# A change to a kernel

A Trainium2 kernel in raw Bass. Each change is traced through the code before it is run; then its result is given, and at the end why.

## The reference

~~~python
import numpy as np
import jax
import jax.numpy as jnp
def _softmax(x, axis=-1):
    return jax.nn.softmax(x, axis=axis)
def _gelu(x):
    return jax.nn.gelu(x, approximate=True)
def _silu(x):
    return jax.nn.silu(x)
def _sigmoid(x):
    return jax.nn.sigmoid(x)
def _layernorm(x, axis=-1, eps=1e-05):
    m = jnp.mean(x, axis=axis, keepdims=True)
    v = jnp.var(x, axis=axis, keepdims=True)
    return (x - m) / jnp.sqrt(v + eps)
def _scatter_add(tgt, idx, src, axis=0):
    return tgt.at[idx].add(src)
def _segment_sum(src, seg, n):
    return jax.ops.segment_sum(src, seg, n)
kernel_name = 'mk_sandwich_d1_jaxref_r8_21cedd'
def setup_inputs(seed: int=0):
    np.random.seed(seed)
    _w = jnp.asarray
    def _L0_attn_setup():
        import jax, jax.numpy as jnp
        import numpy as np
        B, S, H_DIM = (2, 256, 256)
        N_HEADS, D_HEAD = (16, 128)
        key = jax.random.key(seed)
        k1, k2, k3 = jax.random.split(key, 3)
        x = jax.random.normal(k1, (B, S, H_DIM), dtype=jnp.float32)
        w_qkv = jax.random.normal(k2, (H_DIM, 3 * N_HEADS * D_HEAD), dtype=jnp.float32) * 0.02
        w_o = jax.random.normal(k3, (N_HEADS * D_HEAD, H_DIM), dtype=jnp.float32) * 0.02
        return {'x': x, 'w_qkv': w_qkv, 'w_o': w_o}
    _L0_attn_in = _L0_attn_setup()
    def _L0_ffn_setup():
        import jax, jax.numpy as jnp
        import numpy as np
        EPS = 1e-08
        def _bit_quant(w):
            scale = jnp.maximum(jnp.mean(jnp.abs(w)), EPS)
            w_ternary = jnp.clip(jnp.round(w / scale), -1.0, 1.0)
            return w + jax.lax.stop_gradient(w_ternary - w)
        key = jax.random.key(seed)
        k = jax.random.split(key, 5)
        emb, dff = (256, 1024)
        B, S = (4, 256)
        x = jax.random.normal(k[0], (B, S, emb), dtype=jnp.float32)
        w1 = jax.random.normal(k[1], (dff, emb), dtype=jnp.float32) * 0.02
        b1 = jax.random.normal(k[2], (dff,), dtype=jnp.float32) * 0.02
        w2 = jax.random.normal(k[3], (emb, dff), dtype=jnp.float32) * 0.02
        b2 = jax.random.normal(k[4], (emb,), dtype=jnp.float32) * 0.02
        return {'x': x, 'w1': w1, 'b1': b1, 'w2': w2, 'b2': b2}
    _L0_ffn_in = _L0_ffn_setup()
    _d = {'L0_attn_x': _L0_attn_in['x'], 'L0_attn_w_qkv': _L0_attn_in['w_qkv'], 'L0_attn_w_o': _L0_attn_in['w_o'], 'L0_ffn_w1': _L0_ffn_in['w1'], 'L0_ffn_b1': _L0_ffn_in['b1'], 'L0_ffn_w2': _L0_ffn_in['w2'], 'L0_ffn_b2': _L0_ffn_in['b2']}
    _x0 = _d['L0_attn_x']
    _d['L0_attn_x'] = jax.random.normal(jax.random.fold_in(jax.random.key(seed), 1), (1, 2048, 256), dtype=_x0.dtype)
    del _x0
    return _d
def reference(L0_attn_x, L0_attn_w_qkv, L0_attn_w_o, L0_ffn_w1, L0_ffn_b1, L0_ffn_w2, L0_ffn_b2):
    def _L0_attn_ref(x, w_qkv, w_o):
        import jax, jax.numpy as jnp
        import numpy as np
        B, S, H_DIM = (2, 256, 256)
        N_HEADS, D_HEAD = (16, 128)
        b, s, _ = x.shape
        qkv = jnp.einsum('bsh,hf->bsf', x, w_qkv)
        qkv = qkv.reshape(b, s, 3, N_HEADS, D_HEAD)
        q, k, v = (qkv[:, :, 0], qkv[:, :, 1], qkv[:, :, 2])
        q = q.transpose(0, 2, 1, 3)
        k = k.transpose(0, 2, 1, 3)
        v = v.transpose(0, 2, 1, 3)
        scores = jnp.einsum('bhqd,bhkd->bhqk', q, k) / jnp.sqrt(jnp.float32(D_HEAD))
        probs = jax.nn.softmax(scores, axis=-1)
        values = jnp.einsum('bhqk,bhkd->bhkd', probs, v)
        values = values.transpose(0, 2, 1, 3).reshape(b, s, N_HEADS * D_HEAD)
        out = jnp.einsum('bsf,fh->bsh', values, w_o)
        return out
    def _L0_ffn_ref(x, w1, b1, w2, b2):
        import jax, jax.numpy as jnp
        import numpy as np
        EPS = 1e-08
        def _bit_quant(w):
            scale = jnp.maximum(jnp.mean(jnp.abs(w)), EPS)
            w_ternary = jnp.clip(jnp.round(w / scale), -1.0, 1.0)
            return w + jax.lax.stop_gradient(w_ternary - w)
        w1q = _bit_quant(w1)
        w2q = _bit_quant(w2)
        h = jnp.einsum('bsd,fd->bsf', x, w1q) + b1
        h = jax.nn.gelu(h, approximate=False)
        return jnp.einsum('bsf,df->bsd', h, w2q) + b2
    x = L0_attn_x
    x = x + _layernorm(_L0_attn_ref(_layernorm(x, axis=-1), L0_attn_w_qkv, L0_attn_w_o), axis=-1)
    x = x + _layernorm(_L0_ffn_ref(_layernorm(x, axis=-1), L0_ffn_w1, L0_ffn_b1, L0_ffn_w2, L0_ffn_b2), axis=-1)
    return x
_drawn_inputs = setup_inputs
def setup_inputs(seed=0):
    import zlib
    import numpy as np
    out = dict(_drawn_inputs(seed))
    spreads = {}
    factors = {'L0_ffn_b1': 64.0, 'L0_ffn_b2': 64.0}
    for name, (base, spread) in spreads.items():
        noise = np.random.default_rng([zlib.crc32(name.encode()), seed]).standard_normal(out[name].shape)
        drawn = base * np.exp(spread * noise) if base else spread * noise
        out[name] = jnp.asarray(drawn.astype(out[name].dtype))
    for name, factor in factors.items():
        out[name] = (out[name] * factor).astype(out[name].dtype)
    return out
~~~

## The kernel

This version passes the check below.

~~~python
from contextlib import ExitStack
import concourse.bass as bass
from concourse import mybir
F32 = mybir.dt.float32
F32R = mybir.dt.float32r
ALU = mybir.AluOpType
ACT = mybir.ActivationFunctionType
AX_X = mybir.AxisListType.X
P = 128
BANK = 512
LN_EPS = 1e-5
QUANT_EPS = 1e-8
def need(eng, sem, count):
    if isinstance(count, int) and count <= 0:
        return
    eng.wait_ge(sem, count)
def sandwich_block(nc, x_in, wqk_in, wv_in, wo_in, w1_in, b1_in, w2_in, b2_in, out):
    TOKENS, HID = x_in.shape
    HEADS, _, HC, D = wv_in.shape
    DFF = w1_in.shape[2]
    TILES = TOKENS // P
    UNITS = TILES
    BANKS = TOKENS // BANK
    FT = DFF // P
    LAST = HEADS - 1
    SCALE = float(D) ** -0.5
    assert D == P and HID == HC * P and UNITS == 4 * BANKS and BANKS == 4 and HEADS % 2 == 0
    YS = TILES // 2
    XB = 4
    BT = TILES // XB
    FFN_PIECES = HC * DFF // BANK
    CHUNK = 2 * P
    CHUNKS = TOKENS // CHUNK
    with ExitStack() as ctx:
        def sb(name, shape, dt=F32):
            return ctx.enter_context(nc.sbuf_tensor(name, shape, dt))
        def sem(name):
            return ctx.enter_context(nc.semaphore(name))
        xt_hi = sb("xt_hi", [P, HC, TOKENS], F32R)
        xt_lo = sb("xt_lo", [P, HC, TOKENS], F32R)
        k_hi = sb("k_hi", [P, 2, TOKENS], F32R)
        k_lo = sb("k_lo", [P, 2, TOKENS], F32R)
        q_hi = sb("q_hi", [P, 2, BANK], F32R)
        q_lo = sb("q_lo", [P, 2, BANK], F32R)
        v_hi = sb("v_hi", [P, 2, BANK], F32R)
        v_lo = sb("v_lo", [P, 2, BANK], F32R)
        probs = sb("probs", [P, 2, TOKENS])
        acc = sb("acc", [P, TILES, HID])
        wqk_hi = sb("wqk_hi", [P, 2, HC, 2 * D], F32R)
        wqk_lo = sb("wqk_lo", [P, 2, HC, 2 * D], F32R)
        wqk_raw = sb("wqk_raw", [P, HC, 2 * D])
        wv_hi = sb("wv_hi", [P, 2, HC, D], F32R)
        wv_lo = sb("wv_lo", [P, 2, HC, D], F32R)
        wv_raw = sb("wv_raw", [P, HC, D])
        wo_hi = sb("wo_hi", [P, 2, HID], F32R)
        wo_lo = sb("wo_lo", [P, 2, HID], F32R)
        wo_raw = sb("wo_raw", [P, HID])
        w2_hi = sb("w2_hi", [P, FT, HID], F32R)
        w2_lo = sb("w2_lo", [P, FT, HID], F32R)
        hid_hi = sb("hid_hi", [P, 2, FT, CHUNK], F32R)
        hid_lo = sb("hid_lo", [P, 2, FT, CHUNK], F32R)
        c_row = sb("c_row", [P, BANK])
        c_col = sb("c_col", [P, BANKS, BANKS])
        tmp = sb("tmp", [P, 2, BANK])
        ffn_raw = sb("ffn_raw", [P, 2, BANK])
        x_stage = sb("x_stage", [P, BT, HID])
        ident = sb("ident", [P, P])
        ones = sb("ones", [P, P])
        b1 = sb("b1", [P, FT])
        b2 = sb("b2", [P, HID])
        qmax = sb("qmax", [P, 2, BANKS])
        negmax = sb("negmax", [P, 2])
        rowsum = sb("rowsum", [P, 2, BANKS])
        total = sb("total", [P, 2])
        rinv = sb("rinv", [P, 2])
        stats = sb("stats", [P, BT, 6])
        mv = sb("mv", [P, TILES, 2])
        var_eps = sb("var_eps", [P, TILES])
        rstd = sb("rstd", [P, TILES])
        neg_half = sb("neg_half", [P, BT])
        abs_piece = sb("abs_piece", [P, 2 * FFN_PIECES])
        scale = sb("scale", [P, 2])
        abs_sum = sb("abs_sum", [P, 2])
        half_scale = sb("half_scale", [P, 2])
        neg_half_scale = sb("neg_half_scale", [P, 2])
        xn = probs[:, :, :].rearrange("p a (t d) -> p (a t) d", d=HID)
        w1_hi = k_hi[:, 0, :].rearrange("p (c f) -> p c f", c=HC)
        w1_lo = k_lo[:, 0, :].rearrange("p (c f) -> p c f", c=HC)
        hidden = probs
        ps_s = ctx.enter_context(nc.psum_tensor("ps_s", [P, BANKS, BANK], F32))
        ps_c = ctx.enter_context(nc.psum_tensor("ps_c", [P, BANK], F32))
        ps_x = ctx.enter_context(nc.psum_tensor("ps_x", [P, 3, BANK], F32))
        X_VALUES, X_QUERIES, X_KEYS = 0, 1, 2
        ps_f = [ps_x[:, X_KEYS, :], ps_c[:, :]]
        x_loaded = [sem(f"x_loaded{b}") for b in range(XB)]
        consts_loaded = sem("consts_loaded")
        wqk_loaded = sem("wqk_loaded")
        wv_loaded = sem("wv_loaded")
        wo_loaded = sem("wo_loaded")
        const_made = sem("const_made")
        ln_var = sem("ln_var")
        ln_rstd = sem("ln_rstd")
        ln_step = sem("ln_step")
        xn_ready = sem("xn_ready")
        xt_ready = sem("xt_ready")
        xt_hi_done = sem("xt_hi_done")
        xt_lo_done = sem("xt_lo_done")
        abs_done = sem("abs_done")
        scale_ready = sem("scale_ready")
        acc_zeroed = sem("acc_zeroed")
        thresholds = sem("thresholds")
        wqk_hi_done = sem("wqk_hi_done")
        wqk_split = sem("wqk_split")
        wv_hi_done = sem("wv_hi_done")
        wv_split = sem("wv_split")
        wo_hi_done = sem("wo_hi_done")
        wo_split = sem("wo_split")
        c_cleared = sem("c_cleared")
        s_ready = sem("s_ready")
        qmax_done = sem("qmax_done")
        max_ready = sem("max_ready")
        exp_done = sem("exp_done")
        rinv_ready = sem("rinv_ready")
        c_added = sem("c_added")
        c_row_done = sem("c_row_done")
        c_turned = sem("c_turned")
        c_col_done = sem("c_col_done")
        k_ready = sem("k_ready")
        k_hi_done = sem("k_hi_done")
        k_lo_done = sem("k_lo_done")
        q_ready = sem("q_ready")
        q_hi_done = sem("q_hi_done")
        q_lo_done = sem("q_lo_done")
        v_ready = sem("v_ready")
        v_hi_done = sem("v_hi_done")
        v_lo_done = sem("v_lo_done")
        y_ready = sem("y_ready")
        y_used = sem("y_used")
        sum_step = sem("sum_step")
        piece_loaded = [sem(f"piece_loaded{i}") for i in range(2)]
        quant_step = sem("quant_step")
        piece_done = sem("piece_done")
        x_again = sem("x_again")
        tr_ready = sem("tr_ready")
        tr_hi_done = sem("tr_hi_done")
        tr_lo_done = sem("tr_lo_done")
        h_ready = sem("h_ready")
        gelu_done = sem("gelu_done")
        h_hi_done = sem("h_hi_done")
        h_lo_done = sem("h_lo_done")
        f_ready = sem("f_ready")
        f_used = sem("f_used")
        local_step = sem("local_step")
        rows_done = sem("rows_done")
        y_stored = sem("y_stored")
        x_tiles = x_in.rearrange("(b t p) d -> b p t d", b=XB, p=P)
        out_tiles = out.rearrange("(c t p) d -> c p t d", t=2, p=P)
        w1_pieces = w1_in.rearrange("p c (s n) -> (c s) p n", n=BANK)
        w2_pieces = w2_in.rearrange("p (s f) d -> s p (f d)", f=BANK // HID)
        block = ctx.enter_context(nc.Block())
        @block.sync
        def _(sp):
            for b in range(XB):
                sp.dma_start(acc[:, b * BT:(b + 1) * BT, :], x_tiles[b]).then_inc(x_loaded[b], 16)
            sp.dma_start(wqk_raw[:, :, :], wqk_in[0]).then_inc(wqk_loaded, 16)
            sp.dma_start(wv_raw[:, :, :], wv_in[0]).then_inc(wv_loaded, 16)
            sp.dma_start(wo_raw[:, :], wo_in[0]).then_inc(wo_loaded, 16)
            sp.dma_start(b1[:, :], b1_in).then_inc(consts_loaded, 16)
            sp.dma_start(b2[:, :], b2_in.partition_broadcast(P)).then_inc(consts_loaded, 16)
            def head_of(w, h):
                if isinstance(h, int):
                    return w[h]
                return w[bass.ds(h, 1)].squeeze(0)
            def query_key_weights(h):
                need(sp, wqk_split, h)
                sp.dma_start(wqk_raw[:, :, :], head_of(wqk_in, h)).then_inc(wqk_loaded, 16)
            def value_output_weights(h):
                need(sp, wv_split, h)
                sp.dma_start(wv_raw[:, :, :], head_of(wv_in, h)).then_inc(wv_loaded, 16)
                need(sp, wo_split, h)
                sp.dma_start(wo_raw[:, :], head_of(wo_in, h)).then_inc(wo_loaded, 16)
            query_key_weights(1)
            for i in range(2 * FFN_PIECES):
                need(sp, abs_done, i - 1)
                src = w1_pieces[i] if i < FFN_PIECES else w2_pieces[i - FFN_PIECES]
                sp.dma_start(ffn_raw[:, i % 2, :], src).then_inc(piece_loaded[i % 2], 16)
            with sp.Fori(2, HEADS) as h:
                query_key_weights(h)
                value_output_weights(h - 1)
            value_output_weights(LAST)
            sp.wait_ge(abs_done, 2 * FFN_PIECES)
            for i in range(2 * FFN_PIECES):
                need(sp, piece_done, i - 1)
                src = w1_pieces[i] if i < FFN_PIECES else w2_pieces[i - FFN_PIECES]
                sp.dma_start(ffn_raw[:, i % 2, :], src).then_inc(piece_loaded[i % 2], 16)
            for b in range(XB):
                need(sp, tr_ready, 2 * b)
                sp.dma_start(x_stage[:, :, :], x_tiles[b]).then_inc(x_again, 16)
            for c in range(CHUNKS):
                sp.wait_ge(rows_done, c + 1)
                sp.dma_start(out_tiles[c], acc[:, 2 * c:2 * c + 2, :]).then_inc(y_stored, 16)
            sp.wait_ge(y_stored, 16 * CHUNKS)
        @block.gpsimd
        def _(pool):
            pool.memset(neg_half[:, :], -0.5).then_inc(const_made, 1)
            pool.memset(ones[:, :], 1.0).then_inc(const_made, 1)
            pool.memset(ident[:, :], 0.0).then_inc(const_made, 1)
            pool.wait_ge(const_made, 3)
            pool.affine_select(out=ident[:, :], in_=ident[:, :], compare_op=ALU.not_equal, fill=1.0, base=0,
                               pattern=[[-1, P]], channel_multiplier=1).then_inc(const_made, 1)
            def inverse_deviation(k, tiles):
                pool.wait_ge(ln_var, k + 1)
                n = tiles.stop - tiles.start
                pool.tensor_tensor(rstd[:, tiles], var_eps[:, tiles], neg_half[:, 0:n], ALU.pow).then_inc(ln_rstd, 1)
            def split(h, raw, hi, lo, loaded, hi_done, done):
                unit = ones[:, 0:1] if len(raw.shape) == 2 else ones[:, 0:1].unsqueeze(2)
                pool.wait_ge(loaded, 16 * (h + 1))
                pool.tensor_tensor(hi, raw, unit.broadcast_to(list(raw.shape)), ALU.mult).then_inc(hi_done, 1)
                pool.wait_ge(hi_done, h + 1)
                pool.tensor_tensor(lo, raw, hi.bitcast(F32), ALU.subtract).then_inc(done, 1)
            def split_query_key(h, par):
                split(h, wqk_raw[:, :, :], wqk_hi[:, par, :, :], wqk_lo[:, par, :, :], wqk_loaded, wqk_hi_done, wqk_split)
            def split_value_output(h, par):
                split(h, wv_raw[:, :, :], wv_hi[:, par, :, :], wv_lo[:, par, :, :], wv_loaded, wv_hi_done, wv_split)
                split(h, wo_raw[:, :], wo_hi[:, par, :], wo_lo[:, par, :], wo_loaded, wo_hi_done, wo_split)
            for b in range(XB):
                inverse_deviation(b, slice(b * BT, (b + 1) * BT))
            split_query_key(0, 0)
            pool.wait_ge(xn_ready, XB)
            pool.memset(acc[:, :, :], 0.0).then_inc(acc_zeroed, 1)
            split_query_key(1, 1)
            split_value_output(0, 0)
            with pool.Fori(0, HEADS // 2 - 1) as it:
                for par in range(2):
                    h = 2 * it + (2 + par)
                    pool.wait_ge(q_ready, 8 * it + (4 * par + 4))
                    split_query_key(h, par)
                    pool.wait_ge(c_added, UNITS * (2 * it + (1 + par)))
                    split_value_output(h - 1, 1 - par)
            pool.wait_ge(c_added, UNITS * LAST)
            split_value_output(LAST, LAST % 2)
            pool.wait_ge(thresholds, 3)
            pool.wait_ge(s_ready, BANKS * UNITS * LAST)
            steps = 0
            for i in range(2 * FFN_PIECES):
                m = i // FFN_PIECES
                part = slice((i % FFN_PIECES) * BANK, (i % FFN_PIECES + 1) * BANK)
                hi = (k_hi[:, 0, :], w2_hi[:, :, :].rearrange("p f d -> p (f d)"))[m][:, part]
                lo = (k_lo[:, 0, :], w2_lo[:, :, :].rearrange("p f d -> p (f d)"))[m][:, part]
                raw = ffn_raw[:, i % 2, :]
                pool.wait_ge(piece_loaded[i % 2], 16 * (FFN_PIECES + i // 2 + 1))
                def then(ins):
                    nonlocal steps
                    steps += 1
                    ins.then_inc(quant_step, 1)
                    pool.wait_ge(quant_step, steps)
                then(pool.tensor_scalar(tmp[:, 0, :], raw, half_scale[:, m:m + 1], None, ALU.is_gt))
                then(pool.tensor_scalar(tmp[:, 1, :], raw, neg_half_scale[:, m:m + 1], None, ALU.is_lt))
                then(pool.tensor_tensor(tmp[:, 0, :], tmp[:, 0, :], tmp[:, 1, :], ALU.subtract))
                then(pool.tensor_tensor(tmp[:, 0, :], tmp[:, 0, :], raw, ALU.subtract))
                then(pool.tensor_tensor(tmp[:, 1, :], tmp[:, 0, :], raw, ALU.add))
                then(pool.tensor_copy(hi, tmp[:, 1, :]))
                pool.tensor_tensor(lo, tmp[:, 1, :], hi.bitcast(F32), ALU.subtract).then_inc(piece_done, 1)
                pool.wait_ge(piece_done, i + 1)
            sets = XB
            def both_norms(b):
                nonlocal sets
                for _ in range(2):
                    inverse_deviation(sets, slice(b * BT, (b + 1) * BT))
                    sets += 1
            both_norms(0)
            for c in range(CHUNKS + 1):
                if c:
                    inverse_deviation(sets, slice(2 * c - 2, 2 * c))
                    sets += 1
                if c % 2 == 0 and c // 2 + 1 < XB:
                    both_norms(c // 2 + 1)
        @block.tensor
        def _(pe):
            def product(ps, pairs, first=True, last=True):
                n = 3 * len(pairs)
                i = 0
                for ah, al, bh, bl in pairs:
                    for a, b in ((ah, bh), (ah, bl), (al, bh)):
                        ins = pe.matmul(ps, a, b, start=first and i == 0, stop=last and i == n - 1)
                        i += 1
                return ins
            def project(ps, w_h, w_l, cols, chunk):
                toks = slice(chunk * BANK, (chunk + 1) * BANK)
                return product(ps, [(w_h[:, c, cols], w_l[:, c, cols], xt_hi[:, c, toks], xt_lo[:, c, toks])
                                    for c in range(HC)])
            def queries(ps, par, chunk):
                return project(ps, wqk_hi[:, par], wqk_lo[:, par], slice(0, D), chunk)
            def keys(ps, par, chunk):
                return project(ps, wqk_hi[:, par], wqk_lo[:, par], slice(D, 2 * D), chunk)
            pe.wait_ge(const_made, 4)
            for g in range(TILES // 2):
                pe.wait_ge(xn_ready, g // 2 + 1)
                need(pe, xt_lo_done, g - 3)
                for c in range(HC):
                    for t in range(2):
                        ins = pe.transpose(ps_s[:, g % 4, (2 * c + t) * P:(2 * c + t + 1) * P],
                                           xn[:, 2 * g + t, c * P:(c + 1) * P], ident[:, :])
                ins.then_inc(xt_ready, 1)
            pe.wait_ge(wqk_split, 1)
            for c in range(BANKS):
                pe.wait_ge(xt_lo_done, max(2 * c + 2, 4 + c + 1))
                keys(ps_s[:, c, :], 0, c).then_inc(k_ready, 1)
                if c == 0:
                    queries(ps_x[:, X_QUERIES, :], 0, 0).then_inc(q_ready, 1)
            def scores(h, par, r, bank):
                n = UNITS * h + r
                need(pe, exp_done, BANKS * (n - 1) + bank + 1)
                if bank == 0 and r % 4 == 0:
                    pe.wait_ge(q_lo_done, 4 * h + r // 4 + 1)
                if r == 0:
                    pe.wait_ge(k_lo_done, 4 * h + bank + 1)
                qs = slice((r % 4) * P, (r % 4 + 1) * P)
                ks = slice(bank * BANK, (bank + 1) * BANK)
                q = (r // 4) % 2
                product(ps_s[:, bank, :], [(q_hi[:, q, qs], q_lo[:, q, qs], k_hi[:, par, ks], k_lo[:, par, ks])])\
                    .then_inc(s_ready, 1)
            def sums_over_queries(n, u):
                pe.wait_ge(rinv_ready, n + 1)
                for b in range(BANKS):
                    ins = pe.matmul(ps_c[32 * b:32 * b + 1, :], rinv[:, u % 2:u % 2 + 1],
                                    probs[:, u % 2, b * BANK:(b + 1) * BANK], start=u == 0, stop=u == UNITS - 1)
                ins.then_inc(c_added, 1)
            def output(y, par):
                vb, x = (y // 2) % 2, y % 2
                for s in range(2):
                    ts = slice((y % 2) * CHUNK + s * P, (y % 2) * CHUNK + (s + 1) * P)
                    ins = product(ps_x[:, x, s * HID:(s + 1) * HID],
                                  [(v_hi[:, vb, ts], v_lo[:, vb, ts], wo_hi[:, par, :], wo_lo[:, par, :])])
                ins.then_inc(y_ready, 1)
            def slot(h, par, r, h0=False, last=False, after=False):
                n, c = UNITS * h + r, r // 4
                if not after:
                    for bank in range(BANKS):
                        scores(h, par, r, bank)
                if r == 0 and not h0 or r > 0 and not after:
                    if r == 1 and not h0:
                        pe.wait_ge(c_row_done, h)
                    if h0 and r == 1:
                        pe.wait_ge(c_cleared, 1)
                    sums_over_queries(n - 1, (r - 1) % UNITS)
                if r % 4 == 0 and not last and not after:
                    need(pe, k_lo_done, 4 * (h + 1) + c)
                    if r == 0:
                        pe.wait_ge(wqk_split, h + 2)
                    if r == 4 and not h0:
                        pe.wait_ge(c_col_done, h)
                    keys(ps_x[:, X_KEYS, :], 1 - par, c).then_inc(k_ready, 1)
                if r % 4 == 1 and not h0:
                    need(pe, y_used, YS * (h - 1) + 2 * c - 1)
                    if r == 1:
                        pe.wait_ge(wv_split, h)
                    project(ps_x[:, X_VALUES, :], wv_hi[:, 1 - par], wv_lo[:, 1 - par], slice(0, D), c).then_inc(v_ready, 1)
                if r % 4 == 2 and not after and not (last and c == 3):
                    need(pe, y_used, YS * (h - 1) + 2 * c)
                    queries(ps_x[:, X_QUERIES, :], par if c < 3 else 1 - par, (c + 1) % 4).then_inc(q_ready, 1)
                if r == 2 and not h0:
                    pe.wait_ge(c_row_done, h)
                    pe.wait_ge(k_lo_done, 4 * HEADS if last or after else 4 * (h + 1) + 1)
                    for s in range(BANKS):
                        ins = pe.matmul(ps_x[:, X_KEYS, 4 * s:4 * s + 4], c_row[:, s * P:(s + 1) * P],
                                        ident[:, 0:P:32], start=True, stop=True)
                    ins.then_inc(c_turned, 1)
                if r % 4 == 3 and not h0:
                    pe.wait_ge(v_lo_done, 4 * (h - 1) + c + 1)
                    if r == 3:
                        pe.wait_ge(wo_split, h)
                    output(2 * c, 1 - par)
                    if after or last and c == 3:
                        pe.wait_ge(y_used, YS * (h - 1) + 2 * c)
                    else:
                        pe.wait_ge(q_lo_done, 4 * h + c + 2)
                    output(2 * c + 1, 1 - par)
                if h0 and r == 12:
                    pe.wait_ge(abs_done, 2 * FFN_PIECES + 2)
                    pe.matmul(ps_x[:, X_VALUES, 0:2], ones[:, :], abs_sum[:, :], start=True, stop=True)\
                        .then_inc(scale_ready, 1)
                if h0 and r == 15:
                    pe.wait_ge(thresholds, 1)
            def head(h, par, h0=False, last=False, after=False):
                for r in range(UNITS):
                    slot(h, par, r, h0, last, after)
            head(0, 0, h0=True)
            head(1, 1)
            with pe.Fori(1, HEADS // 2 - 1) as it:
                head(2 * it, 0)
                head(2 * it + 1, 1)
            head(LAST - 1, 0)
            head(LAST, 1, last=True)
            head(HEADS, 0, after=True)
            pe.wait_ge(piece_done, 2 * FFN_PIECES)
            def turn_block_input(b):
                pe.wait_ge(xn_ready, XB + b + 1)
                for g in range(2 * b, 2 * b + 2):
                    need(pe, tr_lo_done, g - 1)
                    for c in range(HC):
                        for t in range(2):
                            ins = pe.transpose(ps_x[:, g % 2, (2 * c + t) * P:(2 * c + t + 1) * P],
                                               x_stage[:, (2 * g + t) % BT, c * P:(c + 1) * P], ident[:, :])
                    ins.then_inc(tr_ready, 1)
            def up(c):
                pe.wait_ge(tr_lo_done, c + 1)
                toks = slice(c * CHUNK, (c + 1) * CHUNK)
                for f in range(FT):
                    if f % 2 == 0:
                        need(pe, gelu_done, FT * (c - 1) + f + 2)
                    fs = slice(f * P, (f + 1) * P)
                    product(ps_s[:, f // 2, (f % 2) * CHUNK:(f % 2 + 1) * CHUNK],
                            [(w1_hi[:, k, fs], w1_lo[:, k, fs], xt_hi[:, k, toks], xt_lo[:, k, toks]) for k in range(HC)])\
                        .then_inc(h_ready, 1)
            def down(c):
                pe.wait_ge(h_lo_done, c + 1)
                need(pe, f_used, c - 1)
                for t in range(2):
                    ts = slice(t * P, (t + 1) * P)
                    ins = product(ps_f[c % 2][:, t * HID:(t + 1) * HID],
                                  [(hid_hi[:, c % 2, f, ts], hid_lo[:, c % 2, f, ts], w2_hi[:, f, :], w2_lo[:, f, :])
                                   for f in range(FT)])
                ins.then_inc(f_ready, 1)
            pe.wait_ge(y_used, YS * HEADS)
            turn_block_input(0)
            for c in range(CHUNKS):
                up(c)
                if c:
                    down(c - 1)
                if c % 2 and (c + 1) // 2 < XB:
                    turn_block_input((c + 1) // 2)
            down(CHUNKS - 1)
        @block.scalar
        def _(act):
            for g in range(TILES // 2):
                act.wait_ge(xt_ready, g + 1)
                act.activation(xt_hi[:, :, g * CHUNK:(g + 1) * CHUNK],
                               ps_s[:, g % 4, :].rearrange("p (c n) -> p c n", c=HC), ACT.Copy).then_inc(xt_hi_done, 1)
            def keys(h, par, c, src):
                act.wait_ge(k_ready, 4 * h + c + 1)
                act.activation(k_hi[:, par, c * BANK:(c + 1) * BANK], src, ACT.Copy).then_inc(k_hi_done, 1)
            def queries(h, c):
                act.wait_ge(q_ready, 4 * h + c + 1)
                act.activation(q_hi[:, c % 2, :], ps_x[:, X_QUERIES, :], ACT.Copy, scale=SCALE).then_inc(q_hi_done, 1)
            for c in range(BANKS):
                keys(0, 0, c, ps_s[:, c, :])
                if c == 0:
                    queries(0, 0)
            def exp_unit(n, r):
                act.wait_ge(max_ready, n + 1)
                for b in range(BANKS):
                    act.activation(probs[:, r % 2, b * BANK:(b + 1) * BANK], ps_s[:, b, :], ACT.Exp,
                                   bias=negmax[:, r % 2:r % 2 + 1], scale=1.0,
                                   accum_out=rowsum[:, r % 2, b:b + 1]).then_inc(exp_done, 1)
            def slot(h, par, r, h0=False, last=False, after=False):
                c = r // 4
                if r == 1 and not h0:
                    act.wait_ge(c_added, UNITS * h)
                    need(act, c_turned, h - 1)
                    act.activation(c_row[:, :], ps_c[:, :], ACT.Copy).then_inc(c_row_done, 1)
                if r % 4 == 1 and not last and not after:
                    keys(h + 1, 1 - par, c, ps_x[:, X_KEYS, :])
                if r % 4 == 2 and not h0:
                    act.wait_ge(v_ready, 4 * (h - 1) + c + 1)
                    if c < 2:
                        need(act, y_ready, YS * (h - 2) + 2 * c + 6)
                    act.activation(v_hi[:, c % 2, :], ps_x[:, X_VALUES, :], ACT.Copy).then_inc(v_hi_done, 1)
                if r % 4 == 3 and not after and not (last and c == 3):
                    queries(h, c + 1)
                if not after:
                    exp_unit(UNITS * h + r, r)
            def head(h, par, h0=False, last=False, after=False):
                for r in range(UNITS):
                    slot(h, par, r, h0, last, after)
            head(0, 0, h0=True)
            head(1, 1)
            with act.Fori(1, HEADS // 2 - 1) as it:
                head(2 * it, 0)
                head(2 * it + 1, 1)
            head(LAST - 1, 0)
            head(LAST, 1, last=True)
            head(HEADS, 0, after=True)
            act.wait_ge(consts_loaded, 32)
            def split_turned(g):
                act.wait_ge(tr_ready, g + 1)
                act.activation(xt_hi[:, :, g * CHUNK:(g + 1) * CHUNK],
                               ps_x[:, g % 2, :].rearrange("p (c n) -> p c n", c=HC), ACT.Copy).then_inc(tr_hi_done, 1)
            split_turned(0)
            split_turned(1)
            for c in range(CHUNKS):
                need(act, h_lo_done, c - 1)
                for f in range(FT):
                    if f % 2 == 0:
                        act.wait_ge(h_ready, FT * c + f + 2)
                    act.activation(hidden[:, c % 2, f * CHUNK:(f + 1) * CHUNK],
                                   ps_s[:, f // 2, (f % 2) * CHUNK:(f % 2 + 1) * CHUNK], ACT.Gelu,
                                   bias=b1[:, f:f + 1], scale=1.0).then_inc(gelu_done, 1)
                if c % 2 and (c + 1) // 2 < XB:
                    split_turned(c + 1)
                    split_turned(c + 2)
        @block.vector
        def _(dve):
            ln_steps = 0
            def variances(sets, tiles, src, wait_src=None):
                nonlocal ln_steps
                for i, t in enumerate(tiles):
                    dve.bn_stats(stats[:, i, :], src(t)).then_inc(ln_step, 1)
                    ln_steps += 1
                first = ln_steps - len(tiles)
                for i, t in enumerate(tiles):
                    dve.wait_ge(ln_step, first + i + 1)
                    dve.bn_aggr(mv[:, t, :], stats[:, i, :]).then_inc(ln_step, 1)
                    ln_steps += 1
                dve.wait_ge(ln_step, ln_steps)
                a, b = tiles[0], tiles[-1] + 1
                dve.tensor_scalar(var_eps[:, a:b], mv[:, a:b, 1], LN_EPS, None, ALU.add).then_inc(ln_var, 1)
            def normalise(dst, src, t):
                return dve.tensor_scalar(dst, src, mv[:, t, 0:1], rstd[:, t:t + 1], ALU.subtract, ALU.mult)
            batch = [list(range(b * BT, (b + 1) * BT)) for b in range(XB)]
            def normalise_input(b):
                dve.wait_ge(ln_rstd, b + 1)
                for t in batch[b]:
                    ins = normalise(xn[:, t, :], acc[:, t, :], t)
                ins.then_inc(xn_ready, 1)
            for b in range(XB):
                dve.wait_ge(x_loaded[b], 16)
                if b:
                    dve.wait_ge(ln_step, ln_steps)
                variances(b, batch[b], lambda t: acc[:, t, :])
                if b:
                    normalise_input(b - 1)
            normalise_input(XB - 1)
            for g in range(TILES // 2):
                dve.wait_ge(xt_hi_done, g + 1)
                hi = xt_hi[:, :, g * CHUNK:(g + 1) * CHUNK]
                dve.tensor_tensor(xt_lo[:, :, g * CHUNK:(g + 1) * CHUNK],
                                  ps_s[:, g % 4, :].rearrange("p (c n) -> p c n", c=HC), hi.bitcast(F32),
                                  ALU.subtract).then_inc(xt_lo_done, 1)
            dve.memset(ps_c[:, :], 0.0).then_inc(c_cleared, 1)
            def keys(h, par, c, src):
                dve.wait_ge(k_hi_done, 4 * h + c + 1)
                ks = slice(c * BANK, (c + 1) * BANK)
                dve.tensor_tensor(k_lo[:, par, ks], src, k_hi[:, par, ks].bitcast(F32), ALU.subtract).then_inc(k_lo_done, 1)
            def queries(h, c):
                dve.wait_ge(q_hi_done, 4 * h + c + 1)
                dve.scalar_tensor_tensor(out=q_lo[:, c % 2, :], in0=ps_x[:, X_QUERIES, :], scalar=SCALE,
                                         in1=q_hi[:, c % 2, :].bitcast(F32), op0=ALU.mult, op1=ALU.subtract)\
                    .then_inc(q_lo_done, 1)
            for c in range(BANKS):
                keys(0, 0, c, ps_s[:, c, :])
                if c == 0:
                    queries(0, 0)
            def sum_magnitudes(i):
                dve.wait_ge(piece_loaded[i % 2], 16 * (i // 2 + 1))
                dve.tensor_reduce(abs_piece[:, i:i + 1], ffn_raw[:, i % 2, :], AX_X, ALU.add,
                                  apply_absolute_value=True).then_inc(abs_done, 1)
            def sum_pieces():
                dve.wait_ge(abs_done, 2 * FFN_PIECES)
                for m in range(2):
                    dve.tensor_reduce(abs_sum[:, m:m + 1], abs_piece[:, m * FFN_PIECES:(m + 1) * FFN_PIECES], AX_X,
                                      ALU.add).then_inc(abs_done, 1)
            def make_thresholds():
                dve.wait_ge(scale_ready, 1)
                dve.tensor_scalar(scale[:, :], ps_x[:, X_VALUES, 0:2], 1.0 / (HID * DFF), QUANT_EPS, ALU.mult, ALU.max)\
                    .then_inc(thresholds, 1)
                dve.wait_ge(thresholds, 1)
                dve.tensor_scalar(half_scale[:, :], scale[:, :], 0.5, None, ALU.mult).then_inc(thresholds, 1)
                dve.tensor_scalar(neg_half_scale[:, :], scale[:, :], -0.5, None, ALU.mult).then_inc(thresholds, 1)
            def bank_max(n, r, bank):
                dve.wait_ge(s_ready, 4 * n + bank + 1)
                dve.tensor_reduce(qmax[:, r % 2, bank:bank + 1], ps_s[:, bank, :], AX_X, ALU.max).then_inc(qmax_done, 1)
            def row_max(n, r):
                dve.wait_ge(qmax_done, 4 * n + BANKS)
                dve.tensor_reduce(negmax[:, r % 2:r % 2 + 1], qmax[:, r % 2, :], AX_X, ALU.max,
                                  negate=True).then_inc(max_ready, 1)
            def row_sum(n, u):
                dve.wait_ge(exp_done, BANKS * (n + 1))
                dve.tensor_reduce(total[:, u % 2:u % 2 + 1], rowsum[:, u % 2, :], AX_X, ALU.add).then_inc(sum_step, 1)
                dve.wait_ge(sum_step, n + 1)
                dve.reciprocal(rinv[:, u % 2:u % 2 + 1], total[:, u % 2:u % 2 + 1]).then_inc(rinv_ready, 1)
            def add_rows(h, y):
                dve.wait_ge(y_ready, YS * h + y + 1)
                if y == 0:
                    dve.wait_ge(c_col_done, h + 1)
                    dve.wait_ge(acc_zeroed, 1)
                need(dve, y_used, YS * h + y)
                for s in range(2):
                    tile = 2 * y + s
                    a, b = tile % BANKS, tile // BANKS
                    ins = dve.scalar_tensor_tensor(out=acc[:, tile, :], in0=ps_x[:, y % 2, s * HID:(s + 1) * HID],
                                                   scalar=c_col[:, a, b:b + 1], in1=acc[:, tile, :],
                                                   op0=ALU.mult, op1=ALU.add)
                ins.then_inc(y_used, 1)
            def slot(h, par, r, h0=False, last=False, after=False):
                n, c = UNITS * h + r, r // 4
                if not after:
                    bank_max(n, r, 0)
                    bank_max(n, r, 1)
                if r == 0 and not h0 or r > 0 and not after:
                    row_sum(n - 1, (r - 1) % UNITS)
                if not after:
                    bank_max(n, r, 2)
                    bank_max(n, r, 3)
                    row_max(n, r)
                if r % 4 == 0 and not h0 and (r > 0 or not isinstance(h, int) or h > 1):
                    pair(h - 1 if r else h - 2, (2 * c - 2) % YS)
                if r % 4 == 1 and not last and not after:
                    keys(h + 1, 1 - par, c, ps_x[:, X_KEYS, :])
                if r % 4 == 2 and not h0:
                    dve.wait_ge(v_hi_done, 4 * (h - 1) + c + 1)
                    dve.tensor_tensor(v_lo[:, c % 2, :], ps_x[:, X_VALUES, :], v_hi[:, c % 2, :].bitcast(F32),
                                      ALU.subtract).then_inc(v_lo_done, 1)
                if r % 4 == 3 and not after and not (last and c == 3):
                    queries(h, c + 1)
                if r == 3 and not h0:
                    dve.wait_ge(c_turned, h)
                    need(dve, y_used, YS * (h - 1))
                    dve.tensor_copy(c_col[:, :, :], ps_x[:, X_KEYS, 0:16].rearrange("p (a b) -> p a b", a=BANKS))\
                        .then_inc(c_col_done, 1)
            def pair(h, y):
                add_rows(h, y)
                add_rows(h, y + 1)
            def head(h, par, h0=False, last=False, after=False):
                for r in range(UNITS):
                    slot(h, par, r, h0, last, after)
                    if h0 and 2 <= r < 2 + 2 * FFN_PIECES:
                        sum_magnitudes(r - 2)
                    if h0 and r == 2 + 2 * FFN_PIECES:
                        sum_pieces()
                    if h0 and r == 12:
                        make_thresholds()
            head(0, 0, h0=True)
            head(1, 1)
            with dve.Fori(1, HEADS // 2 - 1) as it:
                head(2 * it, 0)
                head(2 * it + 1, 1)
            head(LAST - 1, 0)
            head(LAST, 1, last=True)
            head(HEADS, 0, after=True)
            pair(LAST, YS - 2)
            sets = XB
            def deviations(tiles, src):
                nonlocal sets
                dve.wait_ge(ln_step, ln_steps)
                variances(sets, tiles, src)
                sets += 1
                dve.wait_ge(ln_rstd, sets)
            def then(ins):
                nonlocal local_steps
                local_steps += 1
                ins.then_inc(local_step, 1)
            def settled():
                dve.wait_ge(local_step, local_steps)
            local_steps = 0
            def block_input(b):
                deviations(batch[b], lambda t: acc[:, t, :])
                for t in batch[b]:
                    then(normalise(acc[:, t, :], acc[:, t, :], t))
                dve.wait_ge(x_again, 16 * (b + 1))
                settled()
                for t in batch[b]:
                    then(dve.tensor_tensor(acc[:, t, :], acc[:, t, :], x_stage[:, t % BT, :], ALU.add))
                settled()
                deviations(batch[b], lambda t: acc[:, t, :])
                for t in batch[b]:
                    ins = normalise(x_stage[:, t % BT, :], acc[:, t, :], t)
                ins.then_inc(xn_ready, 1)
            def split_turned(g):
                dve.wait_ge(tr_hi_done, g + 1)
                toks = slice(g * CHUNK, (g + 1) * CHUNK)
                dve.tensor_tensor(xt_lo[:, :, toks], ps_x[:, g % 2, :].rearrange("p (c n) -> p c n", c=HC),
                                  xt_hi[:, :, toks].bitcast(F32), ALU.subtract).then_inc(tr_lo_done, 1)
            def split_hidden(c):
                dve.wait_ge(gelu_done, FT * (c + 1))
                need(dve, f_ready, c - 1)
                hi, lo = hid_hi[:, c % 2, :, :], hid_lo[:, c % 2, :, :]
                h = hidden[:, c % 2, :].rearrange("p (f n) -> p f n", f=FT)
                dve.tensor_copy(hi, h).then_inc(h_hi_done, 1)
                dve.wait_ge(h_hi_done, c + 1)
                dve.tensor_tensor(lo, h, hi.bitcast(F32), ALU.subtract).then_inc(h_lo_done, 1)
            def finish(c):
                dve.wait_ge(f_ready, c + 1)
                need(dve, rows_done, c)
                ffn = tmp[:, 0, :].rearrange("p (t d) -> p t d", t=2)
                for t in range(2):
                    ins = dve.tensor_tensor(ffn[:, t, :], ps_f[c % 2][:, t * HID:(t + 1) * HID], b2[:, :], ALU.add)
                ins.then_inc(f_used, 1)
                dve.wait_ge(f_used, c + 1)
                deviations([2 * c, 2 * c + 1], lambda t: ffn[:, t % 2, :])
                for t in range(2):
                    then(normalise(ffn[:, t, :], ffn[:, t, :], 2 * c + t))
                settled()
                tiles = slice(2 * c, 2 * c + 2)
                dve.tensor_tensor(acc[:, tiles, :], acc[:, tiles, :], ffn, ALU.add).then_inc(rows_done, 1)
            dve.wait_ge(y_used, YS * HEADS)
            dve.wait_ge(consts_loaded, 32)
            block_input(0)
            split_turned(0)
            split_turned(1)
            for c in range(CHUNKS):
                split_hidden(c)
                if c % 2 and (c + 1) // 2 < XB:
                    split_turned(c + 1)
                    split_turned(c + 2)
                if c:
                    finish(c - 1)
                if c % 2 == 0 and c // 2 + 1 < XB:
                    block_input(c // 2 + 1)
            finish(CHUNKS - 1)
def kernel(L0_attn_x, L0_attn_w_qkv, L0_attn_w_o, L0_ffn_w1, L0_ffn_b1, L0_ffn_w2, L0_ffn_b2):
    import numpy as np
    import concourse.bacc as bacc
    from concourse.bass_utils import run_bass_kernel_spmd
    x = np.asarray(L0_attn_x)
    batch, tokens, hid = x.shape
    d = P
    heads = L0_attn_w_o.shape[0] // d
    dff = L0_ffn_w1.shape[0]
    hc = hid // P
    w_qkv = np.asarray(L0_attn_w_qkv).reshape(hc, P, 3, heads, d)
    arrays = {
        "x": x.reshape(batch * tokens, hid),
        "w_qk": w_qkv[:, :, 0:2].transpose(3, 1, 0, 2, 4).reshape(heads, P, hc, 2 * d),
        "w_v": w_qkv[:, :, 2].transpose(2, 1, 0, 3),
        "w_o": np.asarray(L0_attn_w_o).reshape(heads, d, hid),
        "w1": np.asarray(L0_ffn_w1).T.reshape(hc, P, dff).transpose(1, 0, 2),
        "b1": np.asarray(L0_ffn_b1).reshape(dff // P, P).T,
        "w2": np.asarray(L0_ffn_w2).T.reshape(dff // P, P, hid).transpose(1, 0, 2),
        "b2": np.asarray(L0_ffn_b2),
    }
    arrays = {f"in_{k}": np.ascontiguousarray(v) for k, v in arrays.items()}
    nc = bacc.Bacc("TRN2", target_bir_lowering=False, num_devices=1)
    ins = [nc.dram_tensor(k, v.shape, mybir.dt.from_np(v.dtype), kind="ExternalInput").ap() for k, v in arrays.items()]
    out = nc.dram_tensor("out", (batch * tokens, hid), F32, kind="ExternalOutput").ap()
    sandwich_block(nc, *ins, out)
    result = run_bass_kernel_spmd(nc, [arrays], core_ids=[0])
    return result.results[0]["out"].reshape(batch, tokens, hid)
~~~

## The check

Each version is built for the chip and then run in the instruction-level simulator with its race detector on. The run must end, and the outputs must be finite and agree with the reference within bounds. A version can fail by a data race, a semaphore race, a deadlock, NaN or inf, wrong values, a read of memory that it has not written, or a refusal by the build. The simulator fills memory that was never written with NaN and refuses most reads of bytes that still belong to an earlier tile.

## Change 1, to the kernel above

~~~diff
--- before.py
+++ after.py
@@ -31,6 +31,8 @@
     FFN_PIECES = HC * DFF // BANK
     CHUNK = 2 * P
     CHUNKS = TOKENS // CHUNK
+    BY_POOL = [1, 3, 5, 7, 9, 11, 13]
+    PE_SUMS = UNITS - len(BY_POOL) + 1
     with ExitStack() as ctx:
         def sb(name, shape, dt=F32):
             return ctx.enter_context(nc.sbuf_tensor(name, shape, dt))
@@ -45,6 +47,7 @@
         v_hi = sb("v_hi", [P, 2, BANK], F32R)
         v_lo = sb("v_lo", [P, 2, BANK], F32R)
         probs = sb("probs", [P, 2, TOKENS])
+        weighted = sb("weighted", [P, TOKENS])
         acc = sb("acc", [P, TILES, HID])
         wqk_hi = sb("wqk_hi", [P, 2, HC, 2 * D], F32R)
         wqk_lo = sb("wqk_lo", [P, 2, HC, 2 * D], F32R)
@@ -122,6 +125,8 @@
         exp_done = sem("exp_done")
         rinv_ready = sem("rinv_ready")
         c_added = sem("c_added")
+        weighted_cleared = sem("weighted_cleared")
+        weighted_added = sem("weighted_added")
         c_row_done = sem("c_row_done")
         c_turned = sem("c_turned")
         c_col_done = sem("c_col_done")
@@ -230,14 +235,31 @@
             pool.memset(acc[:, :, :], 0.0).then_inc(acc_zeroed, 1)
             split_query_key(1, 1)
             split_value_output(0, 0)
-            with pool.Fori(0, HEADS // 2 - 1) as it:
-                for par in range(2):
-                    h = 2 * it + (2 + par)
-                    pool.wait_ge(q_ready, 8 * it + (4 * par + 4))
-                    split_query_key(h, par)
-                    pool.wait_ge(c_added, UNITS * (2 * it + (1 + par)))
-                    split_value_output(h - 1, 1 - par)
-            pool.wait_ge(c_added, UNITS * LAST)
+            def add_weighted(h, u):
+                pool.wait_ge(rinv_ready, UNITS * h + (u + 1))
+                if u == BY_POOL[0]:
+                    pool.wait_ge(weighted_cleared, h + 1)
+                else:
+                    pool.wait_ge(weighted_added, len(BY_POOL) * h + BY_POOL.index(u))
+                pool.tensor_tensor(weighted[:, :], probs[:, u % 2, :],
+                                          weighted[:, :], ALU.add).then_inc(weighted_added, 1)
+            def head(h, par, next_weights=True):
+                need(pool, c_added, PE_SUMS * h)
+                pool.memset(weighted[:, :], 0.0).then_inc(weighted_cleared, 1)
+                for u in BY_POOL:
+                    add_weighted(h, u)
+                    if u == 3 and not (isinstance(h, int) and h == 0):
+                        split_value_output(h, par)
+                    if u == 11 and next_weights:
+                        pool.wait_ge(q_ready, 4 * h + 4)
+                        split_query_key(h + 2, par)
+            head(0, 0)
+            head(1, 1)
+            with pool.Fori(1, HEADS // 2 - 1) as it:
+                head(2 * it, 0)
+                head(2 * it + 1, 1)
+            head(LAST - 1, 0, next_weights=False)
+            pool.wait_ge(c_added, PE_SUMS * LAST)
             split_value_output(LAST, LAST % 2)
             pool.wait_ge(thresholds, 3)
             pool.wait_ge(s_ready, BANKS * UNITS * LAST)
@@ -320,11 +342,17 @@
                 q = (r // 4) % 2
                 product(ps_s[:, bank, :], [(q_hi[:, q, qs], q_lo[:, q, qs], k_hi[:, par, ks], k_lo[:, par, ks])])\
                     .then_inc(s_ready, 1)
-            def sums_over_queries(n, u):
+            def sums_over_queries(n, u, stop=False):
                 pe.wait_ge(rinv_ready, n + 1)
                 for b in range(BANKS):
                     ins = pe.matmul(ps_c[32 * b:32 * b + 1, :], rinv[:, u % 2:u % 2 + 1],
-                                    probs[:, u % 2, b * BANK:(b + 1) * BANK], start=u == 0, stop=u == UNITS - 1)
+                                    probs[:, u % 2, b * BANK:(b + 1) * BANK], start=u == 0, stop=stop)
+                ins.then_inc(c_added, 1)
+            def sums_of_weighted(h):
+                pe.wait_ge(weighted_added, len(BY_POOL) * (h + 1))
+                for b in range(BANKS):
+                    ins = pe.matmul(ps_c[32 * b:32 * b + 1, :], ones[:, 0:1], weighted[:, b * BANK:(b + 1) * BANK],
+                                    start=False, stop=True)
                 ins.then_inc(c_added, 1)
             def output(y, par):
                 vb, x = (y // 2) % 2, y % 2
@@ -343,7 +371,10 @@
                         pe.wait_ge(c_row_done, h)
                     if h0 and r == 1:
                         pe.wait_ge(c_cleared, 1)
-                    sums_over_queries(n - 1, (r - 1) % UNITS)
+                    if last or r - 1 not in BY_POOL:
+                        sums_over_queries(n - 1, (r - 1) % UNITS, stop=after)
+                    if r == 0 and not after:
+                        sums_of_weighted(h - 1)
                 if r % 4 == 0 and not last and not after:
                     need(pe, k_lo_done, 4 * (h + 1) + c)
                     if r == 0:
@@ -456,7 +487,7 @@
             def slot(h, par, r, h0=False, last=False, after=False):
                 c = r // 4
                 if r == 1 and not h0:
-                    act.wait_ge(c_added, UNITS * h)
+                    act.wait_ge(c_added, PE_SUMS * LAST + UNITS if after else PE_SUMS * h)
                     need(act, c_turned, h - 1)
                     act.activation(c_row[:, :], ps_c[:, :], ACT.Copy).then_inc(c_row_done, 1)
                 if r % 4 == 1 and not last and not after:
@@ -468,6 +499,8 @@
                     act.activation(v_hi[:, c % 2, :], ps_x[:, X_VALUES, :], ACT.Copy).then_inc(v_hi_done, 1)
                 if r % 4 == 3 and not after and not (last and c == 3):
                     queries(h, c + 1)
+                if not last and not after and r - 2 in BY_POOL:
+                    act.wait_ge(weighted_added, len(BY_POOL) * h + BY_POOL.index(r - 2) + 1)
                 if not after:
                     exp_unit(UNITS * h + r, r)
             def head(h, par, h0=False, last=False, after=False):
~~~

### Trace

1. The diff, hunk by hunk.
- Constants: `BY_POOL` has seven odd units, and `PE_SUMS = 16 - 7 + 1 = 10`.
- SBUF: new `weighted` [P, 2048] F32, 8192 bytes per partition.
- Semaphores: `weighted_cleared` and `weighted_added`.
- Pool: the weight loop becomes `head`, which clears `weighted`, adds `probs[:, u % 2, :]` seven times, and splits weights at u == 3 and u == 11.
- PE: `sums_over_queries` gets a `stop` argument. `sums_of_weighted` multiplies `ones[:, 0:1]` by `weighted` into `ps_c`. The slot skips odd units except in the last head.
- ACT: the `c_added` count changes, and there is a new wait before `exp_unit`.

2. Does SBUF still fit? In bytes per partition:
- xt 32768, k 32768, q 8192, v 8192, probs 16384, acc 16384: 114688.
- wqk 10240, wv 5120, wo 5120, w2 16384, hid 32768: 184320.
- c_row 2048, c_col 64, tmp 4096, ffn_raw 4096, x_stage 4096, ident and ones 1024, b1 and b2 1056: 200800.
- The small statistics add about 520, giving about 201320.

With 8192 more the total is about 209512. The Trainium skill's SBUF page gives about 208 KiB usable, 212992 bytes, so it fits with about 3.4 KB left.

3. Are the new operands legal? The Pool add reads and writes SBUF only, F32, with equal shapes [128, 2048]. The PE operands are `ones` (F32, written under `const_made`, and PE waited for 4) and `weighted` (F32). Each output is one row of 512 columns in one bank at partition 32b, as for the other sums. Legal.

4. Do the `c_added` counts agree? In head 0, slots r = 1..15 sum u = r-1 when it is not in `BY_POOL`: 0, 2, 4, 6, 8, 10, 12, 14, eight increments. Slot 0 of head 1 sums u = 15, since r-1 = -1 is not in the list, and then `sums_of_weighted(0)` makes 10. ACT in head 1, r = 1 waits for 10. For middle head 7 it waits for 70. In head 15 every unit is summed: 15 in its own slots, and u = 15 in the after head. The total is 150 + 16 = 166, and ACT waits `PE_SUMS * LAST + UNITS` = 166. The counts match.

5. Is the PSUM group intact? `start=u == 0` opens each head, and the weighted product has `start=False`, so it adds. Unit 0 of the next head comes after `pe.wait_ge(c_row_done, h)`, because u = 0 is never skipped. ACT's read of `ps_c` is thus ordered on both sides. The last head closes with `stop=after`.

6. Can `weighted` race? The memset of head h has `need(pool, c_added, PE_SUMS * h)`. The 10h-th increment is on the product that read `weighted` for h-1. The first add waits `weighted_cleared` h+1, and add number i waits `weighted_added` 7h+i, e.g. 7h+3 for u = 7. PE waits 7(h+1). Every dependence on the buffer has a wait, Pool to Pool included.

7. Can `exp_unit` overwrite `probs` while Pool reads it? Pool's add waits `rinv_ready` 16h+u+1, which follows all four exps of the unit. Unit u+2 writes the same half, and ACT first waits `weighted_added` 7h + index + 1 at r = 3, 5, ..., 15, the last for u = 13. For even units, PE issues sums(n-2) before scores(n). The Trainium skill's TensorE page says matmuls complete in program order, so `s_ready` and `max_ready` cover the write. Closed.

8. Are the moved weight splits safe? At u = 11 of head h Pool waits `q_ready` 4h+4, reached at slot 10 with chunk 3 of head h's queries. Its keys were projected in head h-1, so `wqk_hi[:, par]` is free. PE needs `wqk_split` h+2 at slot 0 of head h: `split_query_key(h + 1)` came in head h-1. At u = 3 of head h, `wv_hi[:, par]` was last used for head h-2, whose output ended in slot 15 of head h-1, before the scores behind `rinv_ready` 16h+4. Heads 2..13 come from the loop; head 13 splits 15, head 14 splits none, and values of 15 follow `c_added` 150. Values 0 precede, and 1..14 come at u = 3. Indices are complete.

9. Is there a cycle? ACT slot r needs Pool's unit r-2. Pool at u = 3 of head 1 needs value weights 1. SP loads these after `wqk_split` 2 and `wv_split` 1, both met before Pool's head 0, and after the magnitude pieces, which DVE finishes in head 0. For h = 2, SP first needs `wqk_split` 3, made in head 0. At u = 11 the wait needs PE slot 10, which needs only exps through unit 9 and so adds through unit 7. No cycle.

10. What value does `weighted` hold? PE's own route multiplies `probs` by stationary `rinv[:, u % 2:u % 2 + 1]`, giving the sum over queries of exp / rowsum. The Pool route is `pool.tensor_tensor(weighted[:, :], probs[:, u % 2, :], weighted[:, :], ALU.add)`, then a product with `ones[:, 0:1]`. Does anything apply `rinv` in between? ACT writes `probs` as the raw exp with bias `negmax`, and the add has no scale. `rinv_ready` is waited for but `rinv` is never read by Pool. The seven units enter unnormalised.

11. Could the later layer norm hide this? Layer-normed x and weights at 0.02 give q and k deviation near 0.32 and scores near 0.1, so exp(s - max) is near 0.7 and row sums are near 1400. Seven units add 896 × 0.7, about 630, per key, where the correct total is near 1. Heads 0..14 are thus scaled by about 630. Head 15 has all 16 units on PE (`if last or ...`) and stays near 1. The norm removes a common factor but not this ratio: head 15 practically vanishes from the sum of 16 similar heads, a relative error near sqrt(1/16) = 25 % in the attention branch. Nothing overflows.

12. Weighing. Space, counts, buffer order and progress all close, and every result stays finite. The missing multiplication by `rinv` is certain on every schedule and too large for any reasonable bound. The forecast is finite but wrong outputs.

Verdict before the run: it gives wrong values (chance of passing: 2 in 100).

### Result

The version gave wrong values.

~~~text
output 0 (1, 2048, 256): relative error 1.756e-01 (under 2e-2 is asked for); farthest at (0, 1571, 132): -2.1570863723754883 for -0.5405319929122925
~~~

## Trying a fix

Step 10 found it: `add_weighted` adds raw `probs` and never reads `rinv`. The message's relative error 1.756e-01, and -2.157 against -0.5405 at (0, 1571, 132), fit step 11's finite misweighting of heads. The repair must scale each unit per query row before the add.

~~~diff
--- before.py
+++ after.py
@@ -242,6 +242,7 @@
                 else:
                     pool.wait_ge(weighted_added, len(BY_POOL) * h + BY_POOL.index(u))
-                pool.tensor_tensor(weighted[:, :], probs[:, u % 2, :],
-                                          weighted[:, :], ALU.add).then_inc(weighted_added, 1)
+                pool.scalar_tensor_tensor(out=weighted[:, :], in0=probs[:, u % 2, :],
+                                          scalar=rinv[:, u % 2:u % 2 + 1], in1=weighted[:, :],
+                                          op0=ALU.mult, op1=ALU.add).then_inc(weighted_added, 1)
             def head(h, par, next_weights=True):
                 need(pool, c_added, PE_SUMS * h)
~~~

Each Pool unit now contributes exp / rowsum, as the PE route does. The new read of `rinv` follows `rinv_ready`. Its half is rewritten only after the exps of unit u+2, and ACT holds those until `weighted_added` counts unit u. No count or space changes. What remains is whether the build takes `scalar_tensor_tensor` on Pool; the printed kernel uses it only on DVE. Chance of passing: 90 in 100.

The patched version was refused by the build.

~~~text
ValueError: I-181: Engine Pool is invalid for TensorScalarPtr instruction. Must be DVE. A scalar_tensor_tensor runs only on the Vector engine (DVE), and the compiler refuses the program. Use nc.vector.scalar_tensor_tensor
  line 208, in sandwich_block: @block.gpsimd
  line 257, in _: head(0, 0)
  line 251, in head: add_weighted(h, u)
  line 244, in add_weighted: pool.scalar_tensor_tensor(out=weighted[:, :], in0=probs[:, u % 2, :],
~~~

### A second try, on top of the first

The first try's cause is not refuted: nothing ran. Its patch fell short in form. Message I-181, at line 244 in `add_weighted`, refuses the Pool `scalar_tensor_tensor`, which runs only on DVE. Multiplying and adding must therefore be two Pool instructions with a wait between them. Pool already takes a `[P, 1]` scalar in `tensor_scalar` with `half_scale`, so the form is available. A separate product needs 8192 bytes per partition, and step 2 leaves about 3.4 KB. The product can stand in `probs` itself: in heads 0 to 14 PE skips every unit of `BY_POOL`, so after the exps only Pool reads that half, and head 15 never calls `add_weighted`. The repair scales the half in place, counts that on a semaphore, then restores the plain add.

~~~diff
--- before.py
+++ after.py
@@ -128,4 +128,5 @@
         weighted_cleared = sem("weighted_cleared")
         weighted_added = sem("weighted_added")
+        unit_scaled = sem("unit_scaled")
         c_row_done = sem("c_row_done")
         c_turned = sem("c_turned")
@@ -238,11 +239,13 @@
             def add_weighted(h, u):
                 pool.wait_ge(rinv_ready, UNITS * h + (u + 1))
+                pool.tensor_scalar(probs[:, u % 2, :], probs[:, u % 2, :], rinv[:, u % 2:u % 2 + 1], None,
+                                   ALU.mult).then_inc(unit_scaled, 1)
+                pool.wait_ge(unit_scaled, len(BY_POOL) * h + (BY_POOL.index(u) + 1))
                 if u == BY_POOL[0]:
                     pool.wait_ge(weighted_cleared, h + 1)
                 else:
                     pool.wait_ge(weighted_added, len(BY_POOL) * h + BY_POOL.index(u))
-                pool.scalar_tensor_tensor(out=weighted[:, :], in0=probs[:, u % 2, :],
-                                          scalar=rinv[:, u % 2:u % 2 + 1], in1=weighted[:, :],
-                                          op0=ALU.mult, op1=ALU.add).then_inc(weighted_added, 1)
+                pool.tensor_tensor(weighted[:, :], probs[:, u % 2, :],
+                                   weighted[:, :], ALU.add).then_inc(weighted_added, 1)
             def head(h, par, next_weights=True):
                 need(pool, c_added, PE_SUMS * h)
~~~

`rinv_ready` orders the scaling after the exps and the reciprocal, `unit_scaled` orders the add after the scaling, and ACT's wait on `weighted_added` keeps both `probs` and `rinv` of unit u until the add ends. The count is 7h + index + 1 with seven scalings a head. Space is unchanged and one semaphore is new. The remaining risk is a Pool `tensor_scalar` with `mult` in place, a small step from the printed compares. Chance of passing: 92 in 100.

The patched version passed the check.

The pass confirms that scaling each Pool unit by `rinv` mends the values; the patched version was not run on a chip. Pool now makes an additional pass over each of its units of `probs` to scale it. "Multiplying and adding must therefore be two Pool instructions" is too strong: ACT could scale, with `scale=rinv`. "A separate product needs 8192 bytes" holds only for a whole unit: `tmp`, idle until quantisation, could take it in pieces.

## Why change 1 failed

The deciding rule comes from the reference's softmax and the kernel's code: every query's exponentials must be divided by that query's own row sum before they are added over queries. Before the change PE's stationary `rinv` did this in the same product that added. A product with `ones` cannot restore it, and waiting on `rinv_ready` does not apply `rinv`. A chip executing these lines would compute the same wrong sum (not run).

The build showed a second rule: `scalar_tensor_tensor` is a Vector engine instruction only, so Pool cannot scale and add with it.

The trace in hindsight. Steps 10 and 11 decided it, and both hold. Step 11's estimate of about 25 % in the attention branch is compatible with the 17.56 % measured on the whole output, though no run isolates that branch.

Recounting gives 209512 bytes with about 3,200 left, `c_added` at 10 per head and 166 at the end, and 896 × 0.7 ≈ 627. One line of step 1 is too wide: unit 15 is odd but is not in `BY_POOL`, so PE sums it in every head, as step 4 counts. Step 7's order also serves the patched version, since Pool now writes `probs` in place and ACT's wait holds the next exps of that half until the add is done.

To carry over. When part of a weighted matmul reduction moves to another engine and is finished with a vector of ones, check that the old stationary weight is multiplied in somewhere, not merely waited for, and that the new engine accepts the instruction that does it. A later layer norm cancels only a factor common to every term of the sum. Here head 15 and the units that PE summed in heads 0 to 14 lacked the factor, and the row sums differ from query to query.
